# A change to a kernel

A Trainium2 kernel in raw Bass for eight cores. Each change is traced through the code before it is run; then its result is given, and at the end why.

## The inputs

From the reference program:

~~~python
kernel_name = 'mk_hybrid_d1_jaxref_r4_1393a5'
~~~

The reference program's inputs, by name, type and shape, before any split over the cores:

~~~text
L0_attn_a_hidden_states: float32 [16, 1024, 256]
L0_attn_a_Wq: float32 [256, 256]
L0_attn_a_bq: float32 [256]
L0_attn_a_Wk: float32 [256, 256]
L0_attn_a_bk: float32 [256]
L0_attn_a_Wv: float32 [256, 256]
L0_attn_a_bv: float32 [256]
L0_attn_a_Wo: float32 [256, 256]
L0_attn_a_bo: float32 [256]
L0_attn_a_gru_const: float32 [1, 16, 1, 1]
L0_attn_a_gru_W: float32 [8, 16]
L0_attn_a_gru_b: float32 [8]
L0_attn_a_rel_embed: float32 [80, 16]
L0_attn_b_Wqa: float32 [256, 64]
L0_attn_b_Wqb: float32 [64, 256]
L0_attn_b_Wkva: float32 [256, 32]
L0_attn_b_Wkvb: float32 [32, 128]
L0_attn_b_Wout: float32 [256, 256]
L0_attn_b_bout: float32 [256]
L0_ffn_rhs: float32 [256, 256]
~~~

## The kernel

This version passes the check below. Parts that the changes do not touch are left out, as marked.

~~~python
from contextlib import ExitStack
import numpy as np
import concourse.bass as bass
from concourse import mybir
ALU = mybir.AluOpType
ACT = mybir.ActivationFunctionType
F32 = mybir.dt.float32
BF16 = mybir.dt.bfloat16
AX_X = mybir.AxisListType.X
CORES = 8
P = 128
N = 1024
E = 256
H = 16
D = 16
NT = N // P
KE = E // P
G = 4
HG = H // G
VW = 32
VS = D + 1
BANK = 512
BUCKETS = 80
EXACT = 20
SATURATED = 179
BEFORE = SATURATED - 1
NEAR = 2 * BEFORE + P
REACH = BEFORE + P + 2
OFFSET = REACH - BEFORE
RELW = 2 * REACH + 1
STRIP = 16
# ... lines 32 to 37 left out
EVEN_ROWS = 4 * D
COPY_ROW = K_FAR
K_ODD = COPY_ROW + D
SETS = 3
# ... lines 42 to 49 left out
    half = BUCKETS // 2
# ... lines 51 to 57 left out
        lo = P * j if causal else 0
# ... lines 59 to 62 left out
def max_units():
    units = []
    for i in range(NT):
        end = P * (i + 1)
        for half in range((end + BANK - 1) // BANK):
            lo, hi = half * BANK, min(end, (half + 1) * BANK)
# ... lines 69 to 75 left out
        lo = end
    return segments
def build_kernel(nc, a, out):
    B = a["x"].shape[0]
# ... lines 80 to 96 left out
    with ExitStack() as life:
        def keep(name, shape, dt):
            return life.enter_context(nc.sbuf_tensor(name, shape, dt))
# ... lines 100 to 105 left out
        with ExitStack() as first:
            gall = first.enter_context(nc.sbuf_tensor("gall", [P, B, NT, H], F32))
            tabs = first.enter_context(nc.sbuf_tensor("tabs", [P, H, NEAR], F32))
            tabsb = first.enter_context(nc.sbuf_tensor("tabsb", [P, H, NEAR + 2], BF16))
            tables_in = [[life.enter_context(nc.semaphore(f"{name}_in{hg}")) for hg in range(HG)]
                         for name in ("bf16_tables", "tables")]
            v1 = first.enter_context(nc.sbuf_tensor("values", [P, B, NT, H, VS], F32))
            first_group = (first.enter_context(nc.sbuf_tensor("first_queries", [K_ODD, G, N], BF16)),
                           first.enter_context(nc.sbuf_tensor("first_keys", [K_FAR, G, N], BF16)),
                           life.enter_context(nc.semaphore("first_group_in")),
                           first.enter_context(nc.sbuf_tensor("first_differences", [P, G, N // 2], BF16)))
# ... lines 117 to 121 left out
        early_group = (keep("early_queries", [SH_ROW + 3, G, N], BF16), keep("early_keys", [SH_ROW + 3, 1, N], BF16),
                       life.enter_context(nc.semaphore("early_group_in")))
# ... lines 124 to 155 left out
def front_a(nc, a, ident, identb, eps, qw, rs, tabs, tabsb, skew, far_rows, rs_row, gall, q1, k1, kd1, g1, gate1, vt, B, shared,
# ... lines 157 to 180 left out
    with nc.cleanup_on_exit(), ExitStack() as ctx:
        def sb(name, shape, dt):
            return ctx.enter_context(nc.sbuf_tensor(name, shape, dt))
        def sem(name):
            return nc.alloc_semaphore("fa_" + name)
# ... lines 186 to 232 left out
        vg = [m[:, :, :].rearrange("p k n -> p (k n)").rearrange("p (t c) -> p t c", c=BANK) for m in (tp, qp)]
        VG = NT // 2
        gtp = tp[:, 1, 0:BANK].bitcast(BF16)
        gate_tp = tp[0:H, :, BANK:]
# ... lines 237 to 286 left out
        with nc.Block() as block:
            @block.sync
            def _(sp):
# ... lines 290 to 293 left out
                def store_strips():
                    sp.wait_ge(s_rows, ROW_COPIES)
                    strip = skew[1].rearrange("h (r w) -> h r w", w=RELW)
                    sp.dma_start(strip, row_f32[:].unsqueeze(1).to_broadcast([H, STRIP, RELW])).then_inc(s_strip, 16)
                    sp.wait_ge(s_pairs, 2)
                    strip = skew[0].rearrange("h (r w) -> h r w", w=RELW)
                    for parity, row in enumerate(row_pairs):
                        sp.dma_start(strip[:, parity::2, :],
                                     row[:].unsqueeze(1).to_broadcast([H, STRIP // 2, RELW])).then_inc(s_strip, 16)
                def load_first_group():
                    queries, keys, landed, differences = first_group
# ... lines 305 to 309 left out
                    for slot in range(6):
                        rows = slice(slot * D, (slot + 1) * D)
# ... lines 312 to 315 left out
                    for row, part in ((EVEN_ROWS, 0), (EVEN_ROWS + D, 0), (COPY_ROW, 1)):
                        sp.dma_start(differences[row:row + D], drows[part]).then_inc(landed, 16)
                    for rows, dst in ((0, queries), (1, keys)):
                        sp.dma_start(dst[SH_ROW:SH_ROW + 3],
                                     shared.rows01[:, rows:rows + 1].to_broadcast([3, G, N])).then_inc(landed, 16)
# ... lines 321 to 372 left out
            def _(pool):
# ... lines 374 to 393 left out
                def gate_steps(b):
# ... lines 395 to 397 left out
                    pool.tensor_tensor(z[:, 0], gsig[:, :, 1, :], gc[:].unsqueeze(1).to_broadcast([P, NT, H]),
# ... lines 399 to 414 left out
                    pool.tensor_copy(gs[:, :, 1::3, :],
                                     gs[:, :, 0:1, :].to_broadcast([P, NT, 2, H])).then_inc(s_gp, 1)
# ... lines 417 to 430 left out
            def _(v):
# ... lines 432 to 474 left out
                def table_differences():
                    v.wait_ge(s_rows, ROW_COPIES)
                    for parity, row in enumerate(row_pairs):
                        last = row_plain[:, parity:RELW - 1 + parity].rearrange("h (c k) -> h c k", k=2)
                        place = row[:, parity:RELW - 1 + parity].rearrange("h (c k) -> h c k", k=2)
                        v.tensor_tensor(place[:, :, 1], last[:, :, 1], last[:, :, 0], ALU.subtract).then_inc(s_pairs, 1)
# ... lines 481 to 507 left out
                def copy_v(b, half):
# ... lines 509 to 511 left out
                    v.tensor_tensor(vt[:, b, half * VG:(half + 1) * VG, :, 0:D],
                                    vg[half][:, :, 0:E].rearrange("p t (h d) -> p t h d", h=H),
                                    bv[:].rearrange("p (h d) -> p h d", h=H).unsqueeze(1).to_broadcast([P, VG, H, D]),
# ... lines 515 to 551 left out
            def _(act):
                def deviation(n):
# ... lines 554 to 556 left out
                    act.activation(sd[:], mv[:, :, 1], ACT.Sqrt, bias=eps[:, 0:1]).then_inc(s_sd, 1)
# ... lines 558 to 560 left out
                def gate_exp(b):
                    act.wait_ge(s_wp, WP_ALL)
                    for half in (1, 0):
                        act.wait_ge(s_v, 2 * b + 2 - half)
                        for g in range(2):
                            i = act.activation(gexp[:, half * VG:(half + 1) * VG, g, :],
                                               vg[half][:, :, E + g * H:E + (g + 1) * H], ACT.Exp,
                                               bias=gb_neg[:, g:g + 1], scale=-1.0)
                        i.then_inc(s_ge, 1)
                def high_part(b, j):
# ... lines 571 to 576 left out
                    act.activation(full[:, j % 2, :], qp[:, j % 2, :], ACT.Identity, bias=bqk[:, w, j % KE:j % KE + 1],
# ... lines 578 to 588 left out
                last = a["rel_embed"][BUCKETS // 2 - 1:BUCKETS // 2, :]
                for dst, src in ((rel[:], a["rel_embed"]), (rel_last[:], last.broadcast_to([BUCKETS, H])),
# ... lines 591 to 613 left out
            def _(pe):
                def table_rows():
                    pe.wait_ge(s_tv, TAB_REL)
                    for way in range(2):
                        for lo, hi in cut([], 0, RELW):
                            i = pe.matmul(rows_ps[:, way, lo:hi], rel[:], onehot[:, way, lo:hi], start=True, stop=True)
# ... lines 620 to 629 left out
                def project_v_gates(b):
# ... lines 631 to 636 left out
                    for half in (1, 0):
                        for t in range(VG):
                            at = (half * VG + t) * P
                            for k in range(KE):
                                i = pe.matmul(vg[half][:, t, 0:E + 2 * H], hT[:, k, at:at + P], wvg[:, k, :],
                                              start=(k == 0), stop=(k == KE - 1))
                        i.then_inc(s_v, 1)
                def project_qk(b, j):
# ... lines 645 to 647 left out
                    for c in range(2):
                        for k in range(KE):
                            i = pe.matmul(qp[:, j % 2, c * BANK:(c + 1) * BANK], wqk[:, w, k, m * P:(m + 1) * P],
                                          hT[:, k, c * BANK:(c + 1) * BANK], start=(k == 0), stop=(k == KE - 1))
# ... lines 652 to 659 left out
                def turn_gates(b):
                    pe.wait_ge(s_gp, GATE * (b + 1))
                    pe.wait_ge(s_vt, 2 * (b + 1))
                    for t in range(NT):
                        pe.transpose(gate_tp[:, t * P // BANK, t * P % BANK:t * P % BANK + P], z[:, 3, t, :], ident[:])
# ... lines 665 to 679 left out
def attend(nc, tag, B, life, ident, identb, q, k, values, o, inverse, shared, early, pending, far=None, selectors=None):
    causal = far is None
# ... lines 682 to 684 left out
    with ExitStack() as ctx:
        def sb(name, shape, dt):
            return ctx.enter_context(nc.sbuf_tensor(tag + name, shape, dt))
        def sem(name):
            return ctx.enter_context(nc.semaphore(tag + name))
        prob = sb("prob", [P, 2, G, N], F32)
        QA = [early[0] if n == 0 else sb(f"QA{n}", [K0 if causal else K_ODD, G, N], BF16) for n in range(SETS)]
        KA = [early[1] if n == 0 else sb(f"KA{n}", [KT, KG, N], BF16) for n in range(SETS)]
        if not causal:
            DA = [early[3] if n == 0 else sb(f"DA{n}", [P, G, N // 2], BF16) for n in range(SETS)]
            above = sb("above", [P, 2, N // 2], F32)
        OS, rows01, maskb = shared.out, shared.rows01, shared.maskb
# ... lines 697 to 704 left out
        if not causal:
            kd, g1, gate, far_rows, gall, tabs, tabsb, (bf16_tables_in, f32_tables_in) = far
            table_landed = 16 * P // STRIP
            gates = sb("gates", [P, G, N], F32)
            near = sb("near", [P, 2, NEAR], F32)
            DGB = shared.item[:].rearrange("p k n -> p (k n)").bitcast(BF16).rearrange("p (t g c) -> p t g c", t=NT, g=G)
# ... lines 711 to 717 stand in the diff
        s_select = None if causal else sem("selectors_bf16")
        s_masked = sem("later_keys_cleared") if causal else None
        s_zero = None if causal else sem("difference_rows_cleared")
        s_diff = None if causal else sem("odd_less_even_ready")
        s_above = None if causal else sem("odd_above_even")
        s_ld = [sem(f"group_in{n}") for n in range(SETS)]
# ... lines 724 to 726 left out
        PV_0 = 2
        s_pv = sem("key_block_summed")
        s_max_mm = sem("max_scores_ready")
        MAX_0 = 2
        s_max = sem("max_done")
        s_m = sem("max_parts")
        M_STEPS = 6 if causal else 5
        s_mt = sem("max_transposed")
# ... lines 735 to 741 stand in the diff
        s_den = life.enter_context(nc.semaphore(tag + "sums_in"))
        s_item = life.enter_context(nc.semaphore(tag + "first_item_in"))
        s_inv = life.enter_context(nc.semaphore(tag + "inverse_steps"))
        I_0 = 3 * 16
        s_i = life.enter_context(nc.semaphore(tag + "inverses_stored"))
        PROD_0 = 1
# ... lines 748 to 752 left out
        FIRST_BANKS = 8
        loads = 13 if causal else 18
        early_loads = loads + (1 if causal else 2)
        last = B * HG
        todo_s = score_units(causal)
        todo_m = max_units() if causal else [(i, (g,), 0, N) for i in range(NT) for g in range(G)]
        SU, MU = len(todo_s), len(todo_m)
        assert MU % 2 == 0 and SU % 2 == 0
        through = [sum(u[0] <= j for u in todo_s) for j in range(NT)]
        max_through = [sum(u[0] <= i for u in todo_m) for i in range(NT)]
        steps = []
        for u, (j, heads, _) in enumerate(todo_s):
            of_block = through[j] - (through[j - 1] if j > 0 else 0)
            share = u - (through[j] - of_block)
            unmasked = P * j if causal else 0
            at = [unmasked + (N - unmasked) // P * part // of_block * P for part in (share, share + 1)]
            ranges = [tuple(at)] if at[0] < at[1] else []
            if causal and share == of_block - 1:
                ranges.append((unmasked - P, unmasked))
            steps.append((u, None, []) if causal and j == 0 else (u, j - 1, ranges))
        quarters = [(lo, lo + N // 4) for lo in range(0, N, N // 4)]
        if causal:
            steps.append((None, NT - 1, [(P * (NT - 1), N)]))
        width = [(len(todo_s[u][1]) * (N - todo_s[u][2]) if u is not None else 0) + 4 * sum(hi - lo for lo, hi in ranges)
                 for u, _, ranges in steps]
        max_width = [len(u[1]) * (u[3] - u[2]) + 64 for u in todo_m]
# ... lines 779 to 786 stand in the diff
                plan[behind[m * len(behind) // EARLY]].append((2, m))
            else:
                share = (max_done[m] - max_done[EARLY]) / (1 - max_done[EARLY]) * done[TURN_AT]
                plan[next(i for i in range(len(steps)) if done[i] > share)].append((1, m))
        def planned(i, b, hg):
            units = []
            for ahead, m in plan[i]:
                if not (isinstance(b, int) and b * HG + hg + ahead >= last):
                    nb, nh = following(b, hg) if ahead == 1 else following(*following(b, hg))
                    units.append((b * HG + hg + ahead, nb, nh, m))
            return units
        def visit(eng, turn):
            if B > 1:
                for b in range(B - 1):
                    for hg in range(HG):
                        turn(b, hg, False)
            for hg in range(HG):
                turn(B - 1, hg, hg == HG - 1)
# ... lines 805 to 811 left out
        def near_columns(j):
            lo, hi = max(0, P * j - BEFORE), min(N, P * (j + 1) + BEFORE)
            return lo, hi, slice(lo - P * j + BEFORE, hi - P * j + BEFORE)
        def pair_banks(n, u):
            at = u % 4 if n == 0 else 0
            both = mp if at == 0 else (op[:] if at == 3 else sc[:, at - 1]).rearrange("p (k c) -> p k c", k=2)
            return both[:, 0], both[:, 1]
        def max_bank(n, u):
            if n > 0:
                return mp[:, u % 2]
            at = u % FIRST_BANKS
            half = slice(at % 2 * BANK, (at % 2 + 1) * BANK)
            return mp[:, at] if at < 2 else sc[:, at // 2 - 1, half] if at < 6 else op[:, half]
        def invert(vec, n, step):
            if step == 0:
                vec.wait_ge(s_den, DEN_0 + 16 * n)
                vec.wait_ge(s_i, I_0 + 3 * 16 * n)
                vec.reciprocal(iden[:, 0], den[:]).then_inc(s_inv, 1)
            elif step == 1:
                vec.wait_ge(s_inv, 5 * n + 1)
                vec.tensor_copy(iparts[:, 0], iden[:, 0]).then_inc(s_inv, 1)
            elif step == 2:
                vec.wait_ge(s_inv, 5 * n + 2)
                vec.tensor_tensor(iden[:, 1], iden[:, 0], iparts[:, 0], ALU.subtract).then_inc(s_inv, 1)
            elif step == 3:
                vec.wait_ge(s_inv, 5 * n + 3)
                vec.tensor_copy(iparts[:, 1], iden[:, 1]).then_inc(s_inv, 1)
            elif step == 4:
                vec.wait_ge(s_inv, 5 * n + 4)
                vec.tensor_tensor(iparts[:, 2], iden[:, 1], iparts[:, 1], ALU.subtract).then_inc(s_inv, 1)
        inverse_of_group = inverse.rearrange("b q r n -> (b q) r n")
        def store_inverse(sp, n):
            sp.wait_ge(s_inv, 5 * (n + 1))
            for part in range(3):
# ... lines 846 to 852 stand in the diff
                sp.dma_start(o[b, row:row + D, :], OS[g * VW:g * VW + D, :]).then_inc(s_o, 16)
        def store_last(sp):
            store_group(sp, B - 1, HG - 1)
            store_inverse(sp, last)
        def last_inverses(vec):
            for step in range(5):
                invert(vec, last, step)
        def wait_stored(sp):
            sp.wait_ge(s_o, O_0 + G * 16 * last)
            sp.wait_ge(s_i, I_0 + 3 * 16 * (last + 1))
        def before(b, hg):
            return (b, hg - 1) if hg > 0 else (b - 1, HG - 1)
        def following(b, hg):
            return (b, hg + 1) if hg + 1 < HG else (b + 1, 0)
        with nc.Block() as block:
            @block.sync
            def _(sp):
                def load(b, hg):
                    at = (b * HG + hg) % SETS
# ... lines 872 to 876 left out
                    for slot in range(6):
                        rows = slice(slot * D, (slot + 1) * D)
                        sp.dma_start(QA[at][rows], qrows[QSLOT[slot]]).then_inc(s_ld[at], 16)
                        sp.dma_start(KA[at][rows], krows[KSLOT[slot]]).then_inc(s_ld[at], 16)
                    if causal:
                        sp.dma_start(QA[at][SH_ROW:SH_ROW + 3],
                                     rows01[:, 0:1].to_broadcast([3, G, N])).then_inc(s_ld[at], 16)
                    else:
                        sp.dma_start(QA[at][GT_ROW:GT_ROW + 6], g1[b, :, hg * G:(hg + 1) * G, :]).then_inc(s_ld[at], 16)
                        sp.dma_start(KA[at][GT_ROW:GT_ROW + 6], far_rows[:, hg * G:(hg + 1) * G, :]).then_inc(s_ld[at], 16)
                        sp.dma_start(QA[at][COPY_ROW:COPY_ROW + D], qrows[0]).then_inc(s_ld[at], 16)
                        drows = kd[b, :, hg * G * D:(hg + 1) * G * D, :].rearrange("s (h d) n -> s d h n", h=G)
                        sp.wait_ge(s_zero, SETS - 1)
                        for row, part in ((EVEN_ROWS, 0), (EVEN_ROWS + D, 0), (COPY_ROW, 1)):
                            sp.dma_start(DA[at][row:row + D], drows[part]).then_inc(s_ld[at], 16)
                def shift(n):
                    sp.wait_ge(s_mT, n + 1)
                    at = n % SETS
                    for s in range(3):
                        sp.dma_start(QA[at][SH_ROW + s:SH_ROW + s + 1].rearrange("o g (i c) -> o (g i) c", c=P),
                                     mT[s * G * NT:(s + 1) * G * NT, :]).then_inc(s_sh[at], 16)
                def load_gates(b, hg, half):
                    cols = slice(half * BANK, (half + 1) * BANK)
                    src = gate[b, hg * G:(hg + 1) * G, cols].rearrange("(o g) n -> o g n", o=1)
                    sp.dma_start(gates[:, :, cols], src.broadcast_to([P, G, BANK])).then_inc(s_gates[half], 16)
                for s, start in ((s_exp, EXP_0), (s_pv, PV_0), (s_max, MAX_0), (s_os, OS_0), (s_o, O_0),
                                 (s_den, DEN_0), (s_i, I_0)):
# ... lines 904 to 914 left out
                for n in range(1, SETS):
                    sp.dma_start(KA[n][SH_ROW:SH_ROW + 3],
                                 rows01[:, 1:2].to_broadcast([3, KG, N])).then_inc(s_set, 16)
                    if not causal:
                        sp.dma_start(QA[n][SH_ROW:SH_ROW + 3],
                                     rows01[:, 0:1].to_broadcast([3, G, N])).then_inc(s_set, 16)
                if not causal:
                    load_gates(0, 0, 0)
                    sp.dma_start(OS[0:3 * H, 0:KE * P], selectors[0].rearrange("r k p -> r (k p)")).then_inc(s_select_in, 16)
                    sp.dma_start(OS[:, KE * P:(KE + 1) * P], selectors[1]).then_inc(s_select_in, 16)
                shift(0)
                def turn(b, hg, final):
                    n = b * HG + hg
# ... lines 928 to 932 left out
                    if not (isinstance(b, int) and b == B - 1 and hg >= HG - 2):
# ... lines 934 to 939 left out
                        if n > 0:
                            sp.wait_ge(s_pv, PV_0 + NT * n)
# ... lines 942 to 944 left out
                    if not causal and b == 0 and not final and hg + 1 < HG:
                        pending.load_table(sp, 1, hg + 1)
                    store_inverse(sp, n)
                    if not causal and not final:
                        sp.wait_ge(s_prod, PROD_0 + SU * n + through[max(j for j in range(NT) if near_columns(j)[0] < BANK)])
                        load_gates(*following(b, hg), 0)
                    if not final:
                        shift(n + 1)
                    if n == last - 2:
                        sp.wait_ge(s_o, O_0 + G * 16 * HG)
                        sp.wait_ge(s_i, I_0 + 3 * 16 * (HG + 1))
                        sp.dma_start(shared.inv_sums, inverse[1].rearrange("q r n -> (q r) n")).then_inc(s_item, 16)
                        sp.dma_start(shared.item[:], o[0].rearrange("(k p) n -> p k n", p=P)).then_inc(s_item, 16)
                    if causal and not final:
# ... lines 959 to 961 left out
            def _(pool):
                def clear_later_keys(b, hg, final):
                    n = b * HG + hg
                    for j in range(NT):
                        pool.wait_ge(s_exp, EXP_0 + SU * n + through[j])
# ... lines 967 to 969 left out
                def diagonals(b, hg, t):
                    gate = gall[:, b, t, hg * G:(hg + 1) * G].unsqueeze(2).to_broadcast([P, G, P])
                    pool.tensor_tensor(DGB[:, t], ident[:].unsqueeze(1).to_broadcast([P, G, P]), gate,
                                       ALU.mult).then_inc(s_dgb, 1)
                def turn(b, hg, final):
                    n = b * HG + hg
                    after_next = None
                    if not (isinstance(b, int) and b == B - 1 and hg >= HG - 2):
                        after_next = following(*following(b, hg))
                    if b == 0:
                        pool.wait_ge(f32_tables_in[hg], table_landed)
                    for u, (j, (g,), _) in enumerate(todo_s):
                        lo, hi, place = near_columns(j)
                        if u == 0:
                            pool.wait_ge(s_gates[0], 16 * (n + 1))
                        if g == 0 and hi > BANK and near_columns(j - 1)[1] <= BANK:
                            pool.wait_ge(s_gates[1], 16 * (n + 1))
                        pool.wait_ge(s_near, NEAR_0 + SU * n + u - 1)
                        pool.tensor_tensor(near[:, u % 2, 0:hi - lo], gates[:, g, lo:hi], tabs[:, hg * G + g, place],
                                           ALU.mult).then_inc(s_prod, 1)
                        if g == G - 1 and j > 0 and after_next:
                            pool.wait_ge(s_max, MAX_0 + MU * (n + 1) + max_through[j - 1])
                            diagonals(*after_next, j - 1)
                    if after_next:
                        pool.wait_ge(s_max, MAX_0 + MU * (n + 1) + max_through[NT - 1])
# ... lines 995 to 1001 left out
                        pool.wait_ge(s_max, MAX_0 + max_through[t])
                        diagonals(*following(0, 0), t)
                    visit(pool, turn)
            @block.scalar
            def _(act):
                def copy_out(n):
# ... lines 1008 to 1031 stand in the diff
                            j, heads, lo = todo_s[u]
                            if causal:
                                act.wait_ge(s_scores, SU * n + u + 1)
                            else:
                                act.wait_ge(s_near, NEAR_0 + SU * n + u + 1)
                            act.wait_ge(s_pv, PV_0 + NT * n + j - 1)
                            act.activation(prob[:, j % 2, heads[0]:heads[-1] + 1, lo:], score_view(u, heads, lo),
# ... lines 1039 to 1047 stand in the diff
                        odd_after(1, u)
                    pending.wait_parts_stored(act, B - 1)
                visit(act, turn)
            @block.vector
            def _(vec):
                def max_unit(n, u):
                    i, heads, lo, hi = todo_m[u]
                    vec.wait_ge(s_max_mm, MU * n + u + 1)
                    if not causal:
                        vec.wait_ge(s_above, MU * n + u + 1)
                        vec.tensor_tensor_reduce(out=above[:, u % 2], in0=pair_banks(n, u)[0], in1=above[:, u % 2],
# ... lines 1059 to 1061 left out
                    vec.reduce_max(mx[:, lo // BANK, heads[0]:heads[-1] + 1, i],
                                   max_bank(n, u)[:, 0:len(heads) * (hi - lo)].rearrange("p (g c) -> p g c", g=len(heads)),
                                   AX_X).then_inc(s_max, 1)
                def shift_parts(n):
                    flat = mx[:, 0].rearrange("p g i -> p (g i)")
                    vec.wait_ge(s_max, MAX_0 + MU * (n + 1))
# ... lines 1068 to 1071 left out
                    if not isinstance(n, int) or n > 0:
                        vec.wait_ge(s_mT, n)
                    vec.tensor_tensor(mneg[:], zeros[:], flat, ALU.subtract).then_inc(s_m, 1)
                    vec.wait_ge(s_m, M_STEPS * (n + 1) - 4)
                    vec.tensor_tensor(mparts[:, 0], mneg[:], zeros[:], ALU.add).then_inc(s_m, 1)
                    vec.wait_ge(s_m, M_STEPS * (n + 1) - 3)
                    vec.tensor_tensor(mrest[:], mneg[:], mparts[:, 0], ALU.subtract).then_inc(s_m, 1)
                    vec.wait_ge(s_m, M_STEPS * (n + 1) - 2)
                    vec.tensor_tensor(mparts[:, 1], mrest[:], zeros[:], ALU.add).then_inc(s_m, 1)
                    vec.wait_ge(s_m, M_STEPS * (n + 1) - 1)
                    vec.tensor_tensor(mparts[:, 2], mrest[:], mparts[:, 1], ALU.subtract).then_inc(s_m, 1)
# ... lines 1083 to 1088 stand in the diff
                vec.memset(den[:], 1.0).then_inc(s_ones, 1)
                vec.memset(zeros[:], 0.0).then_inc(s_ones, 1)
                vec.wait_ge(s_ones, 2)
                for u in range(MU):
                    max_unit(0, u)
                shift_parts(0)
                copy_turned(0)
                if not causal:
                    vec.wait_ge(s_select_in, 32)
                    vec.tensor_copy(shared.iselb[:].rearrange("r k p -> r (k p)"), OS[0:3 * H, 0:KE * P]).then_inc(s_select, 1)
                    vec.tensor_copy(maskb[:], OS[:, KE * P:(KE + 1) * P]).then_inc(s_select, 1)
                for u in range(EARLY):
                    max_unit(1, u)
                def add_near(n, u):
                    lo, hi, _ = near_columns(todo_s[u][0])
                    vec.wait_ge(s_scores, SU * n + u + 1)
                    vec.wait_ge(s_prod, PROD_0 + SU * n + u + 1)
                    vec.tensor_tensor(sc[:, u % 2, lo:hi], sc[:, u % 2, lo:hi], near[:, u % 2, 0:hi - lo],
                                      ALU.add).then_inc(s_near, 1)
                def turn(b, hg, final):
                    n = b * HG + hg
                    for i, (u, *_) in enumerate(steps):
                        maxima = planned(i, b, hg)
                        if len(maxima) > 1:
                            m = maxima.pop(0)
                            max_unit(m[0], m[3])
                        if not causal and u is not None:
                            add_near(n, u)
# ... lines 1117 to 1127 stand in the diff
                def pieces(pairs):
                    seen, cuts = set(), []
                    for lo, hi, how in pairs:
                        for c0, c1 in cut([], lo, hi):
                            cuts.append((c0, c1, how, c0 // BANK not in seen))
                            seen.add(c0 // BANK)
                    return cuts
                def scores(n, hg, u):
                    at = n % SETS
                    j, heads, first = todo_s[u]
                    keys = slice(j * P, (j + 1) * P)
                    pe.wait_ge(s_exp, EXP_0 + SU * n + u - 1)
                    if causal:
                        for g in heads:
                            base, opens = 0, True
                            if len(heads) > 1:
                                per_bank = len(heads) // 2
                                base = g % len(heads) // per_bank * BANK + g % per_bank * (N - first) - first
                                opens = g % per_bank == 0
                            for c0, c1 in cut([], base + first, base + N):
                                i = pe.matmul(sc[:, u % 2, c0:c1], KA[at][0:K0, 0, keys],
                                              QA[at][0:K0, g, c0 - base:c1 - base], start=opens, stop=True,
                                              skip_group_check=True)
                    else:
                        g = heads[0]
                        split = near_columns(j)[0]
                        todo = [(0, split, K_FAR), (split, N, K_NEAR)]
                        for c0, c1, rows, opens in pieces(todo):
                            i = pe.matmul(sc[:, u % 2, c0:c1], KA[at][0:rows, g, keys], QA[at][0:rows, g, c0:c1],
                                          start=opens, stop=True, skip_group_check=True)
                    i.then_inc(s_scores, 1)
                def bias(bank, i, g, hg, odd):
# ... lines 1160 to 1173 stand in the diff
                    if n == 0:
# ... lines 1175 to 1206 stand in the diff
                        return
                    at = n % SETS
                    i, heads, lo, hi = todo_m[u]
                    bank = max_bank(n, u)
                    pe.wait_ge(s_max, MAX_0 + MU * n + max(u - (FIRST_BANKS if n == 0 else 2) + 1, 1 - MAX_0))
                    if u in (0, 1) and n == 1:
                        pe.wait_ge(s_mT, 1)
                    elif u == 1 and (not isinstance(n, int) or n > 0):
                        pe.wait_ge(s_mT, n)
                    for g in heads:
                        base = (g - heads[0]) * (hi - lo) - lo
                        x = pe.matmul(bank[:, base + lo:base + hi], QA[at][0:K0, g, i * P:(i + 1) * P],
                                      KA[at][0:K0, 0, lo:hi], start=(g == heads[0]), stop=True, skip_group_check=True)
                        if hi == (i + 1) * P:
                            x = pe.matmul(bank[:, base + hi - P:base + hi], identb[:], maskb[:], start=False,
                                          stop=True, skip_group_check=True)
                    x.then_inc(s_max_mm, 1)
                def turn_maxima(n):
# ... lines 1225 to 1235 stand in the diff
                    own = causal and lo == P * j
                    if own:
                        pe.wait_ge(s_masked, NT * n + j + 1)
# ... lines 1239 to 1246 stand in the diff
                            x = pe.matmul(op[VW * g:VW * g + VS, c0:c1], values[:, b, j, head, :],
                                          prob[:, j % 2, g, c0:c1], start=(j == 0 and c0 in begins),
# ... lines 1249 to 1254 stand in the diff
                    for i, (u, j, ranges) in enumerate(steps):
                        maxima = planned(i, b, hg)
                        if maxima and maxima[0][3] == 0:
                            coming = maxima[0][0]
                            early_one = 1 if coming % SETS == 0 else 0
                            pe.wait_ge(s_ld[coming % SETS], 16 * loads * (coming // SETS + 1 - early_one))
# ... lines 1261 to 1266 left out
                            m = maxima.pop(0)
                            max_scores(m[0], m[2], m[3])
                        for lo, hi in ranges:
                            if j >= 0:
                                sums(n, b, hg, j, lo, hi)
                            elif n > 0:
# ... lines 1273 to 1279 stand in the diff
                            sums(n, b, hg, NT - 1, lo, hi)
                visit(pe, turn)
    return Rest(last_inverses, store_last, wait_stored, s_item)
def middle_and_tail(nc, tag, a, ident, identb, eps, qw, rs, xin, o, inverse, wo_dram, bo_dram, xout, following, B, shared, rest_of,
                    life=None):
    with ExitStack() as ctx:
        def sb(name, shape, dt):
            return ctx.enter_context(nc.sbuf_tensor(tag + name, shape, dt))
        def sem(name):
            return ctx.enter_context(nc.semaphore(tag + name))
# ... lines 1290 to 1392 left out
        with nc.Block() as block:
            @block.sync
            def _(sp):
# ... lines 1396 to 1401 left out
                def store(b):
                    for half in range(2):
                        sp.wait_ge(s_x2, 2 * b + half + 1)
                        tokens = slice(half * NT // 2, (half + 1) * NT // 2)
                        sp.dma_start(xout[b, half * BANK:(half + 1) * BANK].rearrange("(t p) c -> p t c", p=P),
                                     xo[:, tokens]).then_inc(s_store, 16)
                def load_group():
# ... lines 1409 to 1413 left out
                    for slot in range(6):
                        rows = slice(slot * D, (slot + 1) * D)
                        sp.dma_start(queries[rows], qrows[QSLOT[slot]]).then_inc(group_in, 16)
                        sp.dma_start(keys[rows], krows[KSLOT[slot]]).then_inc(group_in, 16)
                    sp.dma_start(queries[SH_ROW:SH_ROW + 3],
                                 shared.rows01[:, 0:1].to_broadcast([3, G, N])).then_inc(group_in, 16)
# ... lines 1420 to 1435 left out
            def _(pool):
# ... lines 1437 to 1442 left out
                def add_bias(n):
                    pool.wait_ge(x_in, 16 * (n + 1))
                    pool.tensor_tensor(x[:], x[:], bo[:].unsqueeze(1).to_broadcast([P, NT, E]), ALU.add).then_inc(s_xb, 1)
# ... lines 1446 to 1459 left out
            def _(v):
# ... lines 1461 to 1488 left out
                def first_residual(n):
                    v.wait_ge(s_xb, n + 1)
                    for half in range(2):
                        tokens = slice(half * NT // 2, (half + 1) * NT // 2)
# ... lines 1493 to 1516 left out
                def second_residual(b):
# ... lines 1518 to 1524 left out
                    for half in range(2):
                        wait_past(v, s_fs, 2 * b + half + 1)
                        tokens = slice(half * NT // 2, (half + 1) * NT // 2)
# ... lines 1528 to 1581 left out
            def _(act):
                def deviation(w, turn, s_one, s_two):
                    act.wait_ge(s_one, turn + 1)
                    act.activation(sd[:, w], mv[:, w, :, 1], ACT.Sqrt, bias=eps[:, 0:1]).then_inc(s_two, 1)
                def rounded(n):
                    wait_past(act, s_tb, 2 * n)
                    for half in range(2):
                        tokens = slice(half * NT // 2, (half + 1) * NT // 2)
                        act.wait_ge(s_clamp, 2 * n + half + 1)
                        act.activation(yb[:, tokens], y[:, tokens], ACT.Identity, bias=unround[:, 0:1]).then_inc(s_yb, 1)
                def copy_operand(b):
                    for half in range(2):
                        cols = slice(half * BANK, (half + 1) * BANK)
                        wait_past(act, s_tb, 2 * b + half + 1)
                        act.activation(yT[:, :, cols], turned_operand(b)[:, half], ACT.Copy).then_inc(s_yT, 1)
# ... lines 1597 to 1654 left out
            def _(pe):
                def turn_operand(b):
                    if b > 0:
                        wait_past(pe, s_x1, 2 * (b + 1))
                    for half in range(2):
                        wait_past(pe, s_yb, 2 * b + half + 1)
                        for k in range(KE):
                            for t in halves[half]:
                                at = t * P - half * BANK
                                i = pe.transpose(turned_operand(b)[:, half, k, at:at + P], yb[:, t, k * P:(k + 1) * P], identb[:])
                        i.then_inc(s_tb, 1)
                def ffn(b, half):
                    pe.wait_ge(s_yT, 2 * b + half + 1)
                    for t in halves[half]:
                        for k in range(KE):
                            i = pe.matmul(ffn_out(b)[:, (t + NT // 2) % NT, :], yT[:, k, t * P:(t + 1) * P], qw[:, k, :],
                                          start=(k == 0), stop=(k == KE - 1), skip_group_check=True)
                    i.then_inc(s_f, 1)
                def spread(n):
# ... lines 1674 to 1679 left out
                    for k in range(KE):
                        for c in range(2):
                            i = pe.matmul(ps[:, 2 + k, c * BANK:(c + 1) * BANK], iselb[:, k, :],
                                          inv_sums[:, c * BANK:(c + 1) * BANK], start=True, stop=True)
                        i.then_inc(s_spread, 1)
                def project(n, half):
                    pe.wait_ge(s_on, KE * (n + 1))
                    for t in range(half * NT // 2, (half + 1) * NT // 2):
                        for k in range(KE):
                            i = pe.matmul(yp[:, t, :], oT[:, k, t * P:(t + 1) * P], wo[:, k, :],
                                          start=(k == 0), stop=(k == KE - 1), skip_group_check=True)
# ... lines 1691 to 1698 left out
                def latents(b):
                    pe.wait_ge(w_in, 16 * n_weights)
                    pe.wait_ge(s_hT, KE * (b + 1))
                    for c in range(2):
                        for k in range(KE):
                            i = pe.matmul(ps[0:QL + KVL, PAIR[b], c * BANK:(c + 1) * BANK], wlat[:, k, :],
                                          hT[:, k, c * BANK:(c + 1) * BANK], start=(k == 0), stop=(k == KE - 1))
                    i.then_inc(s_lat_mm, 1)
                def factors(b, j):
# ... lines 1708 to 1714 left out
                    for m in range(2):
                        for c in range(2):
                            cols = slice(c * BANK, (c + 1) * BANK)
                            if j < 2:
                                i = pe.matmul(ps[:, pa + m, cols], wqb[:, m, j * P:(j + 1) * P], lat[0:QL, cols],
                                              start=True, stop=True)
                            else:
                                i = pe.matmul(ps[0:KVH * D, pa + m, cols], wkv[QL:QL + KVL, m, :],
                                              lat[QL:QL + KVL, cols], start=True, stop=True)
                    i.then_inc(s_rot_mm, 1)
                def project_v(b):
                    pe.wait_ge(s_lat, b + 1)
                    for t in range(NT):
                        i = pe.matmul(v_out(b)[:, t, :], lat[QL:QL + KVL, t * P:(t + 1) * P], wkv[QL:QL + KVL, 2, :],
                                      start=True, stop=True, skip_group_check=True)
# ... lines 1730 to 1759 left out
def constants():
# ... lines 1761 to 1768 left out
    isel = np.zeros((HG, 3, G, HG, G, D), np.float32)
# ... lines 1770 to 1819 left out
~~~

## The check

Each version is built for the chip and then run in the instruction-level simulator with its race detector on. The run must end, and the outputs must be finite and agree with the reference within bounds. A version can fail by a data race, a semaphore race, a deadlock, NaN or inf, wrong values, a read of memory that it has not written, or a refusal by the build. The simulator fills memory that was never written with NaN and refuses most reads of bytes that still belong to an earlier tile. The race detector takes semaphore waits and drains, with what follows from them, as order. Queue order serves between TensorE's matmuls and transposes, except in the row-tile case below; on another engine it does not order a compute instruction's write after an earlier compute instruction's read, whatever the distance. It also counts as data races, when nothing orders them, two engines on one PSUM bank and 32-partition quadrant, reads included; two matmuls from different row tiles of one tiling mode into one bank and quadrant; and two Pool instructions in which different Q7 cores both read or both write the same 16 partitions, the cores being counted from each operand's start partition. A wait on an engine's compute instruction covers its earlier compute instructions. Most reads of SBUF or PSUM bytes last written under another tensor's name are refused, padding included.

## Change 1, to the kernel above

~~~diff
--- before.py
+++ after.py
@@ -711,7 +711,7 @@
         sc = ctx.enter_context(nc.psum_tensor(tag + "sc", [P, 2, N], F32))
         mp = ctx.enter_context(nc.psum_tensor(tag + "mp", [P, 2, BANK], F32))
         op = ctx.enter_context(nc.psum_tensor(tag + "op", [P, N], F32))
-        mtp = mp[:, 1, :].bitcast(BF16)
+        mtp = mp[:, 1 if causal else 0, :].bitcast(BF16)
         s_set = sem("prepared")
         s_ones = sem("ones")
         s_select_in = None if causal else sem("selectors_in")
@@ -735,7 +735,9 @@
         s_mT = sem("max_copied")
         s_sh = [sem(f"shift_in{n}") for n in range(SETS)]
         OS_0 = 1
+        OUT_STEPS = 1 if causal else 2
         s_os = life.enter_context(nc.semaphore(tag + "out_copied"))
+        s_first_half = None if causal else sem("first_half_summed")
         O_0 = G * 16
         s_o = life.enter_context(nc.semaphore(tag + "out_stored"))
         DEN_0 = 16
@@ -779,8 +781,9 @@
         done = [sum(width[:i + 1]) / sum(width) for i in range(len(steps))]
         max_done = [sum(max_width[:m]) / sum(max_width) for m in range(MU)]
         TURN_AT = max(i for i in range(len(steps)) if done[i] <= 1 - LEAD[causal])
-        behind = range(TURN_AT + 2, len(steps))
-        EARLY = sum(m < 1 - done[TURN_AT + 1] for m in max_done)
+        COPY_AT = TURN_AT + (1 if causal else 2)
+        behind = range(COPY_AT + 1, len(steps))
+        EARLY = sum(m < 1 - done[COPY_AT] for m in max_done)
         plan = [[] for _ in steps]
         for m in range(MU):
             if m < EARLY:
@@ -846,7 +849,7 @@
                 sp.dma_start(inverse_of_group[n + HG - 1, part * G:(part + 1) * G, :].rearrange("g (c m) -> (g c) m", m=ROW),
                              iparts[:, part, :]).then_inc(s_i, 16)
         def store_group(sp, b, hg):
-            sp.wait_ge(s_os, OS_0 + b * HG + hg + 1)
+            sp.wait_ge(s_os, OS_0 + OUT_STEPS * (b * HG + hg + 1))
             sp.dma_start(den[:], OS[D::VW, :].rearrange("g (c n) -> g c n", n=ROW)).then_inc(s_den, 16)
             for g in range(G):
                 row = (hg * G + g) * D
@@ -1008,24 +1011,20 @@
                     act.wait_ge(s_pv, PV_0 + NT * (n + 1))
                     act.wait_ge(s_o, O_0 + G * 16 * n)
                     act.wait_ge(s_den, DEN_0 + 16 * n)
-                    if n == 0 and not causal:
-                        act.wait_ge(s_select, 2)
                     act.activation(OS[:], op[:], ACT.Copy).then_inc(s_os, 1)
                 def odd_above(n, u):
                     act.wait_ge(s_diff, MU * n + u + 1)
                     act.wait_ge(s_max, MAX_0 + MU * n + u - 1)
                     act.activation(above[:, u % 2], pair_banks(n, u)[1], ACT.Relu).then_inc(s_above, 1)
                 def odd_after(n, u):
-                    if u == 0:
-                        odd_above(n, 0)
                     if u + 1 < MU:
                         odd_above(n, u + 1)
+                    elif n + 1 < last:
+                        odd_above(n + 1, 0)
                 def turn(b, hg, final):
                     n = b * HG + hg
                     for i, (u, *_) in enumerate(steps):
                         maxima = [] if causal else planned(i, b, hg)
-                        if not causal and n > 0 and u == through[0]:
-                            copy_out(n - 1)
                         for m in maxima[:2]:
                             odd_after(m[0], m[3])
                         if u is not None:
@@ -1039,9 +1038,10 @@
                                            ACT.Exp).then_inc(s_exp, 1)
                         for m in maxima[2:]:
                             odd_after(m[0], m[3])
-                    if causal or final:
+                    if causal:
                         copy_out(n)
                 if not causal:
+                    odd_above(0, 0)
                     for u in range(MU):
                         odd_after(0, u)
                     for u in range(EARLY):
@@ -1083,6 +1083,17 @@
                 def copy_turned(n):
                     vec.wait_ge(s_mt, n + 1)
                     vec.tensor_copy(mT[:], mtp[0:3 * G * NT, 0:P]).then_inc(s_mT, 1)
+                def copy_half(n, half):
+                    if half == 0:
+                        vec.wait_ge(s_first_half, n + 1)
+                    else:
+                        vec.wait_ge(s_pv, PV_0 + NT * (n + 1))
+                    vec.wait_ge(s_o, O_0 + G * 16 * n)
+                    vec.wait_ge(s_den, DEN_0 + 16 * n)
+                    if n == 0:
+                        vec.wait_ge(s_select, 2)
+                    cols = slice(half * BANK, (half + 1) * BANK)
+                    vec.tensor_copy(OS[:, cols], op[:, cols]).then_inc(s_os, 1)
                 if not causal:
                     for n in range(1, SETS):
                         vec.memset(DA[n][SH_ROW:], 0.0).then_inc(s_zero, 1)
@@ -1117,11 +1128,16 @@
                         for m in maxima:
                             max_unit(m[0], m[3])
                         invert(vec, n, i - SU // 2)
-                        if not final and i == TURN_AT:
+                        if not causal and n > 0 and i in (2, 4):
+                            copy_half(n - 1, i // 2 - 1)
+                        if not final and i == COPY_AT - 1:
                             shift_parts(n + 1)
-                        if not final and i == TURN_AT + 1:
+                        if not final and i == COPY_AT:
                             vec.wait_ge(s_sh[n % SETS], 48 * (n // SETS + 1))
                             copy_turned(n + 1)
+                    if final and not causal:
+                        copy_half(n, 0)
+                        copy_half(n, 1)
                 visit(vec, turn)
             @block.tensor
             def _(pe):
@@ -1160,14 +1176,13 @@
                     c0, c1 = max(0, P * i - BEFORE), min(N, P * (i + 1) + BEFORE)
                     at = c0 - P * i + BEFORE
                     head = hg * G + g
-                    x = pe.matmul(bank[:, c0 // 2:c1 // 2], DGB[:, i, g, :], tabsb[:, head, at + odd:at + c1 - c0:2],
+                    pe.matmul(bank[:, c0 // 2:c1 // 2], DGB[:, i, g, :], tabsb[:, head, at + odd:at + c1 - c0:2],
+                              start=True, stop=True, skip_group_check=True)
+                    if c1 < N and not odd:
+                        pe.matmul(bank[:, c1 // 2:], DGB[:, i, g, :],
+                                  tabsb[:, head, NEAR:NEAR + 1].to_broadcast([P, (N - c1) // 2]),
                                   start=False, stop=True, skip_group_check=True)
-                    if c1 < N and not odd:
-                        x = pe.matmul(bank[:, c1 // 2:], DGB[:, i, g, :],
-                                      tabsb[:, head, NEAR:NEAR + 1].to_broadcast([P, (N - c1) // 2]),
-                                      start=False, stop=True, skip_group_check=True)
-                    return x
-                def differences(n, u):
+                def difference_bias(n, hg, u):
                     i, (g,), *_ = todo_m[u]
                     if u % G == 0:
                         pe.wait_ge(s_dgb, NT * n + i + 1)
@@ -1175,32 +1190,40 @@
                         wait_past(pe, s_above, u - 3)
                     else:
                         pe.wait_ge(s_above, MU * n + u)
+                    bias(pair_banks(n, u)[1], i, g, hg, 1)
+                def differences(n, u):
+                    i, (g,), *_ = todo_m[u]
                     at = n % SETS
                     pe.matmul(pair_banks(n, u)[1], QA[at][EVEN_ROWS:K_ODD, g, i * P:(i + 1) * P],
-                              DA[at][EVEN_ROWS:K_ODD, g, :], start=True, stop=True, skip_group_check=True)
+                              DA[at][EVEN_ROWS:K_ODD, g, :], start=False, stop=True,
+                              skip_group_check=True).then_inc(s_diff, 1)
                 def pair_scores(n, hg, u):
                     i, (g,), *_ = todo_m[u]
-                    if u == 0:
-                        if n < HG:
-                            pe.wait_ge(bf16_tables_in[hg], table_landed)
-                        if n > 0:
-                            pe.wait_ge(s_mT, n)
-                        differences(n, 0)
-                        bias(pair_banks(n, 0)[1], i, g, hg, 1).then_inc(s_diff, 1)
+                    if u == 0 and n > 0:
+                        pe.wait_ge(s_mT, n)
                     if n == 0:
                         wait_past(pe, s_max, MAX_0 + u - 3)
                     else:
                         pe.wait_ge(s_max, MAX_0 + MU * n + u)
                     at = n % SETS
                     even = pair_banks(n, u)[0]
+                    bias(even, i, g, hg, 0)
+                    if u + 1 < MU:
+                        difference_bias(n, hg, u + 1)
                     pe.matmul(even, QA[at][0:EVEN_ROWS, g, i * P:(i + 1) * P], KA[at][0:EVEN_ROWS, g, 0::2],
-                              start=True, stop=True, skip_group_check=True)
+                              start=False, stop=True, skip_group_check=True).then_inc(s_max_mm, 1)
                     if u + 1 < MU:
                         differences(n, u + 1)
-                    bias(even, i, g, hg, 0).then_inc(s_max_mm, 1)
-                    if u + 1 < MU:
-                        i, (g,), *_ = todo_m[u + 1]
-                        bias(pair_banks(n, u + 1)[1], i, g, hg, 1).then_inc(s_diff, 1)
+                    elif 0 < n < last - 1:
+                        first_differences(n + 1, (hg + 1) % HG)
+                def first_differences(n, hg):
+                    if n < HG:
+                        pe.wait_ge(bf16_tables_in[hg], table_landed)
+                    if n > 0:
+                        early_one = 1 if n % SETS == 0 else 0
+                        pe.wait_ge(s_ld[n % SETS], 16 * loads * (n // SETS + 1 - early_one))
+                    difference_bias(n, hg, 0)
+                    differences(n, 0)
                 def max_scores(n, hg, u):
                     if not causal:
                         pair_scores(n, hg, u)
@@ -1225,11 +1248,15 @@
                     pe.wait_ge(s_m, M_STEPS * (n + 1))
                     pe.transpose(mtp[0:3 * G * NT, 0:P], mparts[:].rearrange("p s m -> p (s m)"), identb[:]).then_inc(s_mt, 1)
                 pe.wait_ge(early[2], 16 * early_loads)
+                if not causal:
+                    first_differences(0, 0)
                 for u in range(MU):
                     max_scores(0, 0, u)
                 turn_maxima(0)
                 pe.wait_ge(s_set, 16 * (SETS - 1) * (1 if causal else 2))
                 pe.wait_ge(s_ld[1], 16 * loads)
+                if not causal:
+                    first_differences(1, 1)
                 for u in range(EARLY):
                     max_scores(1, 1, u)
                 def sums(n, b, hg, j, lo, hi):
@@ -1239,8 +1266,10 @@
                     else:
                         pe.wait_ge(s_exp, EXP_0 + SU * n + through[j])
                     begins = [P, BANK] if causal else [0, BANK]
-                    if j == 0 and lo == begins[0]:
+                    if j == 0 and causal and lo == begins[0]:
                         pe.wait_ge(s_os, OS_0 + n)
+                    elif j == 0 and not causal and lo in begins:
+                        pe.wait_ge(s_os, OS_0 + 2 * n - 1 + begins.index(lo))
                     for g in range(G):
                         head = hg if causal else hg * G + g
                         for c0, c1 in cut([], lo, hi):
@@ -1249,6 +1278,8 @@
                                           stop=(j == NT - 1), tile_position=(0, VW * g), skip_group_check=True)
                     if own if causal else hi == N:
                         x.then_inc(s_pv, 1)
+                    elif not causal and j == NT - 1 and hi == BANK:
+                        x.then_inc(s_first_half, 1)
                 def turn(b, hg, final):
                     n = b * HG + hg
                     pe.wait_ge(s_sh[n % SETS], 48 * (n // SETS + 1))
@@ -1273,7 +1304,7 @@
                                 sums(n - 1, *before(b, hg), NT - 1, lo, hi)
                         for m in maxima:
                             max_scores(m[0], m[2], m[3])
-                        if not final and i == TURN_AT + 1:
+                        if not final and i == COPY_AT:
                             turn_maxima(n + 1)
                     if final and not causal:
                         for lo, hi in quarters:
~~~

### Trace

1. The diff, in order:
- `mtp` becomes a view of mp bank 0 in the non-causal case.
- `OUT_STEPS` = 2 and the PE semaphore `s_first_half` are new.
- `COPY_AT` shifts `behind`, `EARLY`, `shift_parts` and `turn_maxima`.
- `store_group` waits on the doubled `s_os` count.
- ACT loses the non-causal `copy_out`. `odd_above(n+1, 0)` moves to the end of the previous group.
- DVE gains `copy_half` at steps 2 and 4, and after the final turn.
- PE issues bias first (start=True), then scores (start=False). `first_differences` runs one group ahead.
- `sums` waits per half of op and increments `s_first_half`.

2. Causal path. `COPY_AT = TURN_AT + 1`, so `behind` is again TURN_AT+2 onwards and `EARLY` is the same expression. `shift_parts` is at TURN_AT and `copy_turned` at TURN_AT+1. `OUT_STEPS` is 1, and ACT still runs `copy_out` each turn. Nothing changes there.

3. Accumulation order. Does bias first with start=True leave stale columns? For i=3, c0=206 and c1=690, so the first matmul writes bank columns 103..344. By the Trainium skill's PSUM page, first_mm clears the bits of the whole 2 KiB bank in the quadrants written, here all four. The even far bias (345..511) has start=False on clear bits and overwrites. The full 512-column score matmul then adds where bits are set and overwrites 0..102. For i=7, c1=N and no far piece is issued. The odd bank behaves alike. The sums are complete.

4. Interleaving. In `pair_scores`, `bias(even)` fills one bank, `difference_bias(u+1)` another, and then both score matmuls follow. For n=0, units u and u+1 have different pairs (mp, sc0, sc1, op). For n>0, even is mp0 and odd is mp1. No start=True falls inside an open group of its own bank. The 64-row even product and the product from partition 64 go to different banks, so adjacent row tiles do not share one.

5. Bank reuse. The even write of unit u at n=0 waits for `MAX_0+u-3`, which means unit u-4 is reduced. The odd write of u+1 waits for s_above u-2, which covers unit u-3. For n>0, `MAX_0+MU*n+u` covers unit u-1 and `MU*n+u` covers the previous ACT read.

6. Early difference. MU=32. `pair_scores(1,31)` calls `first_differences(2, 2)`. It needs s_above>=64, and above(1,31) is issued by `odd_after(1,30)`, so this is reachable. It then writes mp1. Does it hit the transpose? `mtp` is now mp0. `turn_maxima(1)` writes mp0 after s_m, which follows every reduction of group 1. DVE reads mp0 while ACT may read mp1: different banks. `pair_scores(2,0)` waits `s_mT` 2 before writing mp0, and `copy_turned(1)` gives 2. Closed.

7. ACT side. `odd_after(1,31)` calls `odd_above(2,0)`, waiting s_diff 65 and s_max 2+64-1=65, that is unit (1,30), the last reader of above[:,0]. PE issues s_diff 65 inside `pair_scores(1,31)`, so the former pattern "ACT waits for the next difference" holds across the group edge. At the start, ACT waits for s_diff 33 after `odd_after(0,31)`. PE sends it after `turn_maxima(0)`, which needs only DVE. At the end, PE stops at n<last-1 and ACT at n+1<last, so the last difference on both sides is for group last-1.

8. Does the earlier wait hang? `first_differences(n+2)` runs in turn n at or before TURN_AT. It needs s_dgb `NT*(n+2)+1`. Pool issues that diagonal at its unit 7, after s_max shows group n+1's units 0..3 done. For the loads, slot (n+2)%3 was group n-1's, which PE finishes at step 3. Group 3 waits 16*loads*(1+1-1)=16*loads, since slot 0's first load used another semaphore. The exact placement of the load and of the bf16 table DMA is left out. The printed lines of the SP turn put the omitted block before `shift(n+1)`, which is the part that depends on this PE step.

9. DGB overwrite. Pool replaces tile 0 after s_max of unit 3. That reduction waits s_max_mm, whose matmul now follows the even bias. The odd bias of unit 3 is earlier still in the PE order. Closed.

10. Half counters. Four units per key block give ranges 0-256, 256-512, 512-768 and 768-1024. For j=7, step 1 ends at 512 and increments `s_first_half`; step 3 ends at 1024 and increments s_pv. s_os starts at 1. In turn 1, DVE step 2 makes it 2 and step 4 makes it 3. PE at step 4 (lo=0) waits 1+2-1=2; at step 6 (lo=512) it waits 3. For n=0 the waits are 0 and 1, met at once. For n=5 they are 10 and 11, matching 1+2*4+1 and +2. `store_group` for group 0 waits 3.

11. Does DVE block a producer? The copy at step 2 needs PE step 1. PE step 4's range needs that copy only. The copy at step 4 comes after DVE's own step-4 reductions, whose matmuls sit in PE step 4 at the latest; PE step 6 needs it. No cycle. `copy_half(n-1)` also waits for group n-2's stores, issued in SP turn n-1. `invert` at step 16 needs den of group n-1, stored after step 4. In the last turn the quarters of j=7 pass hi=512, so `s_first_half` reaches last.

12. OS hazards with DVE as writer. Are the selector reads closed? `s_select` 2 is awaited for n=0. s_o and s_den cover both DMA reads. The ACT wait `pending.wait_parts_stored` precedes the exponentials. PE waits s_exp before `s_first_half`, so DVE inherits that order. op halves are exactly separate 2 KiB banks, so DVE on bank 0 beside PE on bank 1 is clean. A PSUM-to-SBUF fp32 copy is legal on VectorE. op's padding rows were written by group 0's pair 3 units under the same name.

13. Plan. Ahead-1 units have share below done[TURN_AT], so they lie at or before TURN_AT. `shift_parts` is at TURN_AT+1 and the copy at TURN_AT+2, with ahead-2 units after it. `LEAD` is left out, so the exact `EARLY` is unknown.

14. Weighing. No fault follows from the printed lines. The riskiest new access is the early write into mp bank 1 around the transpose, closed by `mtp` in bank 0 and the wait on `s_above, MU * n + u`. The remaining doubt is the unseen position of the loads awaited in `first_differences`, which could only hang. The forecast is a pass.

Verdict before the run: it passes the check (chance of passing: 83 in 100).

### Result

The version passed the check. It also gave the right result on a Trainium2 chip.

## Why change 1 passed

A near version failed with a data race:

~~~text
RaceCondition: Single-core race (core 0)
READ(AQA1) without proper synchronization with prior op WRITE(AQA1) that updates Aprepared to 32, but this READ only waited on Aprepared >= 0 since its last clear or decrement (48 increments before that are not counted). The prior op is SDMA packets on HWDGE queue of SP (qSPDynamicHW) engines 0,1,2 (#98 on engine 0).
Prior Instruction I-765 :  SP DMACopy out=[dt.bfloat16@AQA1_set+393216:[[4096, 3], [1024, 4], [1, 1024]]] in=[dt.bfloat16@rows_set+131072:[[2048, 3], [0, 4], [1, 1024]]] queue=qSPDynamicHW mode=Copy oob_is_err=True cce_op=AluOpType.bypass single_packet=False ant_dge_precooked=False  update:S[Aprepared]+=16
[cut]
~~~

From that version to this one:

~~~diff
--- before.py
+++ after.py
@@ -1215,5 +1215,5 @@
                     if u + 1 < MU:
                         differences(n, u + 1)
-                    elif n + 1 < last:
+                    elif 0 < n < last - 1:
                         first_differences(n + 1, (hg + 1) % HG)
                 def first_differences(n, hg):
@@ -1256,4 +1256,6 @@
                 pe.wait_ge(s_set, 16 * (SETS - 1) * (1 if causal else 2))
                 pe.wait_ge(s_ld[1], 16 * loads)
+                if not causal:
+                    first_differences(1, 1)
                 for u in range(EARLY):
                     max_scores(1, 1, u)
~~~

The fragile place is the first early difference of group 1. `differences(1, 0)` reads `QA[at][EVEN_ROWS:K_ODD, g, ...]`, which starts at row 64. `QA[1]` also receives a one-time fill of its three shift rows, `QA[n][SH_ROW:SH_ROW + 3]`, counted on `s_set`. In the message that DMA is I-765. Its offset 393216 over the row step 4096 gives row 96, and it brings `Aprepared` to 32.

The near version's guard `n + 1 < last` let `pair_scores(0, ..., 31)` call `first_differences(1, 1)`. PE reached that call before `pe.wait_ge(s_set, ...)`. Inside it PE waits for the tables, `s_ld[1]`, `s_dgb` and `s_above`, but not `s_set`. The detector therefore saw `Aprepared >= 0` only. The reading instruction is cut from the message, but in the near version `differences(1, 0)` is the only printed PE read of `QA[1]` ahead of the `s_set` wait.

This version's guard `0 < n < last - 1` excludes group 0. It calls `first_differences(1, 1)` after the wait for `16 * (SETS - 1) * 2 = 64`, the full count of four fills, and after `s_ld[1]`. Group 2's early difference comes later on PE, so that wait covers it too. The rule comes from the check and the message: an SP DMA is ordered with a PE read only through semaphore waits, with what follows from them; here it is the wait on its count. The DMA page agrees that data has landed only at the full increment.

The trace in hindsight. The forecast was right, but the trace never tested the read that broke the near version. Step 7 placed the call, "PE sends it after `turn_maxima(0)`", without naming the `s_set` wait that stands between them. Step 8 checked loads and diagonals but not the one-time row fills. Step 14 named the transpose bank as riskiest; step 6 had closed that one soundly.



Steps 5 (`wait_past`), 8 (load and table placement), 11 (place of `store_group` in the SP turn) and 13 (`LEAD`) rested on left-out lines. The pass settles those doubts for the checker, the possible hang included. The chip run gave the right result, without proving every order there.

To carry over. When a read is hoisted to the end of the previous group, list every writer of the rows it spans, one-time fills included, and check that a wait on each one's full count, or a wait from which that follows, precedes the first hoisted call on that engine.
